# A change to a kernel

A Trainium2 kernel in Tile. Each change is traced through the code before it is run; then its result is given, and at the end why.

## The inputs

From the reference program:

~~~python
kernel_name = 'mk_conv_attn_hybrid_d2_conv_nchw256_1e4387'
~~~

The reference program's inputs, by name, type and shape:

~~~text
x: float32 [4, 256, 64, 64]
L0_conv_w_off: float32 [27, 256, 3, 3]
L0_conv_b_off: float32 [27]
L0_conv_w_conv: float32 [256, 256, 3, 3]
L1_attn_gamma: float32 [256]
L1_attn_beta: float32 [256]
L1_attn_Wq: float32 [256, 256]
L1_attn_Wk: float32 [256, 256]
L1_attn_Wv: float32 [256, 256]
L1_attn_Wg: float32 [256, 256]
L1_attn_bg: float32 [256]
L1_attn_Wo: float32 [256, 256]
L1_attn_bo: float32 [256]
L1_ffn_router_w: float32 [8, 256]
L1_ffn_w1: float32 [8, 256, 256]
L1_ffn_b1: float32 [8, 256]
L1_ffn_w2: float32 [8, 256, 256]
L1_ffn_b2: float32 [8, 256]
~~~

## The kernel

This version passes the check below. Parts that the changes do not touch are left out, as marked.

~~~python
import math
from contextlib import ExitStack
import concourse.bass as bass
import concourse.tile as tile
from concourse import mybir
from concourse.masks import make_identity
from concourse._compat import with_exitstack
F32 = mybir.dt.float32
I32 = mybir.dt.int32
AF = mybir.ActivationFunctionType
ALU = mybir.AluOpType
AX = mybir.AxisListType
PSUM = bass.MemoryType.PSUM
DRAM = bass.MemoryType.DRAM
P = 128
B, C, H, W = 4, 256, 64, 64
HW = H * W
NCH = C // P
K2 = 9
NR = HW // P
NOFF = 3 * K2
TH, TW = H + 2, W + 3
HEADS, DHEAD = 8, 32
NE = 8
BLK = 512
NT = BLK // P
RB = BLK // W
# ... lines 28 to 33 stand in the diff
    ctx: ExitStack,
    tc: tile.TileContext,
    x: bass.AP,
    w_off: bass.AP,
    b_off: bass.AP,
    w_conv: bass.AP,
    gamma: bass.AP,
    beta: bass.AP,
    wq: bass.AP,
    wk: bass.AP,
    wv: bass.AP,
    wg: bass.AP,
    bg: bass.AP,
    wo: bass.AP,
    bo: bass.AP,
    router_w: bass.AP,
    w1: bass.AP,
    b1: bass.AP,
    w2: bass.AP,
    b2: bass.AP,
    out: bass.AP,
):
    nc = tc.nc
    V, S, T, G = nc.vector, nc.scalar, nc.tensor, nc.gpsimd
    const = ctx.enter_context(tc.tile_pool(name="const", bufs=1))
    dram = ctx.enter_context(tc.tile_pool(name="dram", bufs=1, space=DRAM))
    ident = const.tile([P, P], F32, name="ident")
    make_identity(nc, ident)
    nhalf = const.tile([P, 4], F32, name="nhalf")
    G.memset(nhalf, -0.5)
    def block_diagonal(name, size, value):
        m = const.tile([P, P], F32, name=name)
        mv = m.rearrange("p (g s) -> p g s", s=size)
        G.memset(m, value)
        G.affine_select(
            out=mv, in_=mv, compare_op=ALU.is_ge, fill=0.0, base=0,
            pattern=[[-size, P // size], [0, size]], channel_multiplier=1,
        )
        G.affine_select(
            out=mv, in_=mv, compare_op=ALU.is_ge, fill=0.0, base=size - 1,
            pattern=[[size, P // size], [0, size]], channel_multiplier=-1,
        )
        return m
    group_mean = block_diagonal("group_mean", GROUP, 1.0 / GROUP)
    head_sum = block_diagonal("head_sum", DHEAD, 1.0)
    def per_channel(ap, name):
        t = const.tile([P, NCH], F32, name=name)
        with nc.allow_non_contiguous_dma(reason="a small vector, one element per partition"):
            nc.sync.dma_start(t, ap.rearrange("(ch p) -> p ch", p=P))
        return t
    gamma_c = per_channel(gamma, "gamma_c")
    beta_c = per_channel(beta, "beta_c")
    bg_c = per_channel(bg, "bg_c")
    def load_weight(pool, ap, name):
        t = pool.tile([P, NCH, ap.shape[1]], F32, name=name)
        nc.sync.dma_start(t, ap.rearrange("(ch p) o -> p ch o", p=P))
        return t
    def rstd_of(pool, var, n, name):
        ve = pool.tile([P, n], F32, name=f"{name}_ve", tag=f"ve{n}")
        V.tensor_scalar(ve, var, EPS, None, ALU.add)
        r = pool.tile([P, n], F32, name=f"{name}_rstd", tag=f"rstd{n}")
        G.tensor_tensor(r, ve, nhalf[:, :n], ALU.pow)
        return r
    def layernorm(pool, dst, src, name):
        st = pool.tile([P, NT, V.BN_STATS_DIM], F32, name=f"{name}_st", tag="ln_st")
        mv = pool.tile([P, NT, V.BN_AGGR_DIM], F32, name=f"{name}_mv", tag="ln_mv")
        for i in range(NT):
            V.bn_stats(st[:, i, :], src[:, i, :])
            V.bn_aggr(mv[:, i, :], st[:, i, :])
        r = rstd_of(pool, mv[:, :, 1], NT, name)
        for i in range(NT):
            V.tensor_scalar(
                dst[:, i, :], src[:, i, :], mv[:, i, 0:1], r[:, i : i + 1],
                ALU.subtract, ALU.mult,
            )
    tables = [dram.tile([TH * TW, 2 * C], F32, name=f"table{b}") for b in range(B)]
    t1 = [
        [dram.tile([BLK, C], F32, name=f"t1_{b}_{j}") for j in range(NBLK)]
        for b in range(B)
    ]
    with ExitStack() as actx:
        aw = actx.enter_context(tc.tile_pool(name="a_w", bufs=1))
        ax = actx.enter_context(tc.tile_pool(name="a_x", bufs=2))
        apad = actx.enter_context(tc.tile_pool(name="a_pad", bufs=2))
        ap_ = actx.enter_context(tc.tile_pool(name="a_params", bufs=2))
        atmp = actx.enter_context(tc.tile_pool(name="a_tmp", bufs=1))
        ag = actx.enter_context(tc.tile_pool(name="a_gather", bufs=8))
        asm = actx.enter_context(tc.tile_pool(name="a_sm", bufs=5))
        ast = actx.enter_context(tc.tile_pool(name="a_stage", bufs=2))
        ps_tp = actx.enter_context(tc.tile_pool(name="ps_tp", bufs=4, space=PSUM))
        ps_om = actx.enter_context(tc.tile_pool(name="ps_om", bufs=2, space=PSUM))
        ps_acc = actx.enter_context(tc.tile_pool(name="ps_acc", bufs=2, space=PSUM))
        xraw = {}
        def load_image(b):
            t = ax.tile([P, NCH, HW], F32, name=f"xraw{b}", tag="xraw")
            for ch in range(NCH):
                for h in range(2):
                    cols = slice(h * HW // 2, (h + 1) * HW // 2)
# ... lines 132 to 140 left out
        nc.sync.dma_start(boff_sb, b_off.unsqueeze(1))
        wconv_sb = aw.tile([P, NCH, K2, C], F32, name="wconv_sb")
        nc.sync.dma_start(wconv_sb, w_conv.rearrange("(ch p) k o -> p ch k o", p=P))
        zeros = aw.tile([P, 4 * C], F32, name="zeros")
        G.memset(zeros, 0.0)
        for b in range(B):
            tv = tables[b].rearrange("(y x) (two c) -> y x two c", x=TW, two=2)
            zv = zeros.rearrange("p (a two c) -> p a two c", a=2, two=2)
            nc.sync.dma_start(tv[0, 1 : W + 1, 0, :], zeros[:W, :C])
            nc.sync.dma_start(tv[H, 1 : W + 1, 1, :], zeros[:W, :C])
# ... lines 151 to 155 left out
        gi = atmp.tile([P, 2, NR, K2], I32, name="gi", tag="ki32")
        for half in range(2):
            ps = slice(half * 64, half * 64 + 64)
            G.iota(gi[ps, 0], pattern=[[2, NR], [0, K2]], base=half - 1, channel_multiplier=0)
            G.iota(gi[ps, 1], pattern=[[0, NR], [0, K2]], base=-1, channel_multiplier=1)
        V.tensor_copy(grid, gi)
        ti = atmp.tile([P, 2, NR, K2], I32, name="ti", tag="ki32")
        G.iota(ti[:, 0], pattern=[[0, NR], [1, 3], [0, 3]], base=0, channel_multiplier=0)
        G.iota(ti[:, 1], pattern=[[0, NR], [0, 3], [1, 3]], base=0, channel_multiplier=0)
        V.tensor_copy(taps, ti)
        def prepare(b):
            xr = xraw[b]
            st = asm.tile([P, NCH, NBLK, V.BN_STATS_DIM], F32, name=f"gst{b}", tag="gst", bufs=1)
            mv = asm.tile([P, NCH, V.BN_AGGR_DIM], F32, name=f"gmv{b}", tag="gmv")
            for ch in range(NCH):
                for j in range(NBLK):
                    V.bn_stats(st[:, ch, j, :], xr[:, ch, j * BLK : (j + 1) * BLK])
                V.bn_aggr(mv[:, ch, :], st[:, ch].rearrange("p j s -> p (j s)"))
            pm = ps_om.tile([P, NCH], F32, name=f"pm{b}", tag="om")
            T.matmul(pm, group_mean, mv[:, :, 0], start=True, stop=True)
# ... lines 176 to 178 left out
            V.tensor_tensor(dv, mv[:, :, 0], gm, ALU.subtract)
            V.tensor_tensor(dv, dv, dv, ALU.mult)
            V.tensor_tensor(dv, dv, mv[:, :, 1], ALU.add)
            pv = ps_om.tile([P, NCH], F32, name=f"pv{b}", tag="om")
            T.matmul(pv, group_mean, dv, start=True, stop=True)
# ... lines 184 to 187 left out
            for q in range(NBLK):
# ... lines 189 to 197 left out
                for ch in range(NCH):
                    V.tensor_scalar(
                        xs[:, ch, lo - y0 : hi - y0, 1 : W + 1], xrv[:, ch, lo:hi],
                        gm[:, ch : ch + 1], rs[:, ch : ch + 1], ALU.subtract, ALU.mult,
                    )
                xc = apad.tile([P, NCH, BLK], F32, name=f"xc{b}_{q}", tag="xc")
                for ch in range(NCH):
                    V.tensor_scalar(
                        xc[:, ch, :], xr[:, ch, q * BLK : (q + 1) * BLK],
                        gm[:, ch : ch + 1], rs[:, ch : ch + 1], ALU.subtract, ALU.mult,
                    )
                zt = ast.tile([P, NT, C], F32, name=f"zt{b}_{q}", tag="zt")
                for i in range(NT):
                    tp = ps_tp.tile([P, C], F32, name=f"tpx{b}_{q}_{i}", tag="tp")
                    for ch in range(NCH):
                        T.transpose(
                            tp[:, ch * P : (ch + 1) * P], xc[:, ch, i * P : (i + 1) * P], ident
                        )
                    S.copy(zt[:, i, :], tp)
# ... lines 217 to 223 left out
                po = ps_om.tile([NOFF, BLK], F32, name=f"po{b}_{q}", tag="om")
                for n in range(NCH * K2):
                    ch, k = divmod(n, K2)
                    ki, kj = divmod(k, 3)
                    T.matmul(
                        po, woff_sb[:, ch, k, :], xs[:, ch, ki : ki + RB, kj : kj + W],
                        start=(n == 0), stop=(n == NCH * K2 - 1),
                    )
                oc = asm.tile([NOFF, BLK], F32, name=f"oc{b}_{q}", tag="oc", bufs=2)
                S.activation(oc, po, AF.Identity, bias=boff_sb)
                pt = ps_tp.tile([P, NT, NOFF], F32, name=f"pt{b}_{q}", tag="tp")
                for i in range(NT):
                    T.transpose(
                        pt[:, i, :], oc[:, i * P : (i + 1) * P], ident[:NOFF, :NOFF]
                    )
                V.tensor_copy(om[:, q * NT : (q + 1) * NT, :], pt)
                yield
            shape = [P, 2, NR, K2]
            pos = atmp.tile(shape, F32, name=f"pos{b}", tag="pos")
            V.tensor_tensor(
                pos,
                om[:, :, : 2 * K2].rearrange("p r (k two) -> p two r k", two=2),
                grid, ALU.add,
            )
            V.tensor_tensor(pos, pos, taps, ALU.add)
            V.tensor_scalar(pos, pos, -1.0, float(H), ALU.max, ALU.min)
            pi = atmp.tile(shape, I32, name=f"pi{b}", tag="ki32")
            V.tensor_copy(pi, pos)
# ... lines 252 to 254 left out
            V.tensor_tensor(over, p0, pos, ALU.is_gt)
            V.tensor_tensor(p0, p0, over, ALU.subtract)
            lo = atmp.tile(shape, F32, name=f"lo{b}", tag="over")
            V.tensor_tensor(lo, pos, p0, ALU.subtract)
            hi = atmp.tile(shape, F32, name=f"hi{b}", tag="pos")
            V.tensor_scalar(hi, lo, -1.0, 1.0, ALU.mult, ALU.add)
            idx = ap_.tile([P, NR, K2], I32, name=f"idx{b}", tag="idx")
            V.tensor_scalar(
                p0[:, 0], p0[:, 0], float(TW), float(TW + 1), ALU.mult, ALU.add
            )
            V.tensor_tensor(idx, p0[:, 0], p0[:, 1], ALU.add)
            mask = atmp.tile([P, NR, K2], F32, name=f"mask{b}", tag="mask")
            S.activation(mask, om[:, :, 2 * K2 :], AF.Sigmoid)
            V.tensor_tensor(hi[:, 0], hi[:, 0], mask, ALU.mult)
            V.tensor_tensor(lo[:, 0], lo[:, 0], mask, ALU.mult)
            wts = ap_.tile([P, 4, NR, K2], F32, name=f"wts{b}", tag="wts")
            for c, (wy, wx) in enumerate(((hi, hi), (lo, hi), (hi, lo), (lo, lo))):
                V.tensor_tensor(wts[:, c], wy[:, 0], wx[:, 1], ALU.mult)
            params[b] = idx, wts
        params = {}
        def sample(b):
            xr = xraw[b]
            idx, wts = params[b]
            for r in range(NR):
                acc = ps_acc.tile([P, C], F32, name=f"acc{b}_{r}", tag="acc")
                for ch in range(NCH):
                    T.matmul(
                        acc[:, ch * P : (ch + 1) * P],
                        xr[:, ch, r * P : (r + 1) * P], ident,
                        start=(ch == 0), stop=False,
                    )
                for k in range(K2):
                    g = ag.tile([P, 4 * C], F32, name=f"g{b}_{r}_{k}", tag="g")
                    G.indirect_dma_start(
                        out=g, out_offset=None, in_=tables[b],
                        in_offset=bass.IndirectOffsetOnAxis(ap=idx[:, r, k : k + 1], axis=0),
                    )
                    s = asm.tile([P, C], F32, name=f"s{b}_{r}_{k}", tag="s")
                    S.activation(s, g[:, :C], AF.Copy, scale=wts[:, 0, r, k : k + 1])
                    for c in range(1, 4):
                        V.scalar_tensor_tensor(
                            s, g[:, c * C : (c + 1) * C], wts[:, c, r, k : k + 1], s,
                            ALU.mult, ALU.add,
                        )
                    tp = ps_tp.tile([P, C], F32, name=f"tps{b}_{r}_{k}", tag="tp")
                    for ch in range(NCH):
                        T.transpose(
                            tp[:, ch * P : (ch + 1) * P], s[:, ch * P : (ch + 1) * P], ident
                        )
                    sT = asm.tile([P, C], F32, name=f"sT{b}_{r}_{k}", tag="sT")
                    S.copy(sT, tp)
                    for ch in range(NCH):
                        T.matmul(
# ... lines 308 to 310 left out
                if r % NT == 0:
                    o = ast.tile([P, NT, C], F32, name=f"o{b}_{r}", tag="o")
                V.tensor_copy(o[:, r % NT, :], acc)
                if r % NT == NT - 1:
                    nc.sync.dma_start(
                        t1[b][r // NT].rearrange("(t p) c -> p t c", p=P), o
                    )
                    yield
        for _ in prepare(0):
            pass
        for b in range(B):
            following = iter(())
            if b + 1 < B:
# ... lines 324 to 329 left out
    state_pool = ctx.enter_context(tc.tile_pool(name="state", bufs=1))
    state = [
        [state_pool.tile([P, BLK * C // P], F32, name=f"st{b}_{j}") for j in range(NBLK)]
        for b in range(B)
    ]
    def channel_major(b, j):
        return state[b][j].rearrange("p (ch n) -> p ch n", ch=NCH)
    def token_major(b, j):
        return state[b][j].rearrange("p (t c) -> p t c", c=C)
    def transpose_in(psum_pool, src, name):
        for ch in range(NCH):
            tp = psum_pool.tile([P, BLK], F32, name=f"{name}_{ch}", tag="tp")
            for i in range(NT):
                T.transpose(
                    tp[:, i * P : (i + 1) * P], src[:, i, ch * P : (ch + 1) * P], ident
                )
            yield ch, tp
    att_pool = ctx.enter_context(tc.tile_pool(name="att", bufs=1))
    att = att_pool.tile([P, NCH, B, B], F32, name="att")
    def project(psum_pool, w, src, ch, name):
        ps = psum_pool.tile([P, BLK], F32, name=name, tag="mm")
        for ci in range(NCH):
            T.matmul(
                ps, w[:, ci, ch * P : (ch + 1) * P], src[:, ci, :],
                start=(ci == 0), stop=(ci == NCH - 1),
            )
        return ps
    with ExitStack() as bctx:
        bw = bctx.enter_context(tc.tile_pool(name="b_w", bufs=1))
        bt = bctx.enter_context(tc.tile_pool(name="b_t", bufs=3))
        bs = bctx.enter_context(tc.tile_pool(name="b_s", bufs=2))
        bqk = bctx.enter_context(tc.tile_pool(name="b_qk", bufs=2 * B + 3))
        ps_tp = bctx.enter_context(tc.tile_pool(name="ps_tpb", bufs=3, space=PSUM))
        ps_mm = bctx.enter_context(tc.tile_pool(name="ps_mmb", bufs=4, space=PSUM))
        wq_sb = load_weight(bw, wq, "wq_sb")
        wk_sb = load_weight(bw, wk, "wk_sb")
        parts = bw.tile([P, NCH, B * B, NBLK], F32, name="parts")
        for j in range(NBLK):
            qs, ks = [], []
            for b in range(B):
                t = bt.tile([P, NT, C], F32, name=f"bt{b}_{j}", tag="t")
                nc.sync.dma_start(t, t1[b][j].rearrange("(t p) c -> p t c", p=P))
                layernorm(bs, t, t, f"l1_{b}_{j}")
                layernorm(bs, t, t, f"l2_{b}_{j}")
                mn = channel_major(b, j)
                for ch, tp in transpose_in(ps_tp, t, f"tpb{b}_{j}"):
                    S.activation(
                        mn[:, ch, :], tp, AF.Identity,
                        scale=gamma_c[:, ch : ch + 1], bias=beta_c[:, ch : ch + 1],
                    )
                q = bqk.tile([P, NCH, BLK], F32, name=f"q{b}_{j}", tag="qk")
                k = bqk.tile([P, NCH, BLK], F32, name=f"k{b}_{j}", tag="qk")
                for w, dst, n in ((wq_sb, q, "q"), (wk_sb, k, "k")):
                    for ch in range(NCH):
                        S.copy(dst[:, ch, :], project(ps_mm, w, mn, ch, f"p{n}{b}_{j}_{ch}"))
                qs.append(q)
                ks.append(k)
            for s_ in range(B):
                for t_ in range(B):
                    for ch in range(NCH):
                        junk = bs.tile([P, BLK], F32, name=f"junk{s_}{t_}{ch}_{j}", tag="junk")
                        V.scalar_tensor_tensor(
                            junk, qs[s_][:, ch, :], 1.0, ks[t_][:, ch, :],
                            ALU.mult, ALU.mult,
                            accum_out=parts[:, ch, s_ * B + t_, j : j + 1],
                        )
        per_ch = bw.tile([P, NCH, B * B], F32, name="per_ch")
        V.tensor_reduce(per_ch, parts, AX.X, ALU.add)
        pl = ps_mm.tile([P, NCH * B * B], F32, name="pl", tag="mm")
        T.matmul(pl, head_sum, per_ch.rearrange("p ch n -> p (ch n)"), start=True, stop=True)
        rows = NCH * B
        lg = bw.tile([P, rows, B], F32, name="lg")
        V.tensor_scalar(lg, pl.rearrange("p (r t) -> p r t", t=B), ATT_SCALE, None, ALU.mult)
        mx = bw.tile([P, rows], F32, name="mx")
        V.tensor_reduce(mx, lg, AX.X, ALU.max)
        V.tensor_tensor(
            lg, lg, mx.unsqueeze(2).to_broadcast([P, rows, B]), ALU.subtract
        )
        S.activation(lg, lg, AF.Exp)
        V.tensor_reduce(mx, lg, AX.X, ALU.add)
        V.reciprocal(mx, mx)
        V.tensor_tensor(
# ... lines 412 to 430 stand in the diff
                for ch in range(NCH):
# ... lines 432 to 574 stand in the diff
                        :, j * BLK : (j + 1) * BLK
                    ],
                    oT,
                )
def kernel(**inputs):
    import numpy as np
    import concourse.bacc as bacc
    from concourse.bass_utils import run_bass_kernel_spmd
    a = {n: np.asarray(v) for n, v in inputs.items()}
    laid = {
        "x": a["x"],
        "w_off": a["L0_conv_w_off"].transpose(1, 2, 3, 0).reshape(C, K2, NOFF),
        "b_off": a["L0_conv_b_off"],
        "w_conv": a["L0_conv_w_conv"].transpose(1, 2, 3, 0).reshape(C, K2, C),
        "gamma": a["L1_attn_gamma"],
        "beta": a["L1_attn_beta"],
        "wq": a["L1_attn_Wq"],
        "wk": a["L1_attn_Wk"],
        "wv": a["L1_attn_Wv"],
        "wg": a["L1_attn_Wg"],
        "bg": a["L1_attn_bg"],
        "wo": a["L1_attn_Wo"],
        "bo": a["L1_attn_bo"],
        "router_w": a["L1_ffn_router_w"].T,
        "w1": a["L1_ffn_w1"],
        "b1": a["L1_ffn_b1"].T,
        "w2": a["L1_ffn_w2"],
        "b2": a["L1_ffn_b2"],
    }
    nc = bacc.Bacc("TRN2", target_bir_lowering=False, num_devices=1)
    arrays, args = {}, []
    for name, v in laid.items():
        v = np.ascontiguousarray(v)
        arrays[f"in_{name}"] = v
        args.append(
            nc.dram_tensor(f"in_{name}", v.shape, mybir.dt.from_np(v.dtype), kind="ExternalInput").ap()
        )
    args.append(nc.dram_tensor("out_0", (B, C, H, W), F32, kind="ExternalOutput").ap())
    with tile.TileContext(nc) as tc:
        conv_attn_moe_kernel(tc, *args)
    r = run_bass_kernel_spmd(nc, [arrays], core_ids=[0])
    return r.results[0]["out_0"]
~~~

## The check

Each version is built for the chip and then run in the instruction-level simulator with its race detector on. The run must end, and the outputs must be finite and agree with the reference within bounds. A version can fail by a data race, a semaphore race, a deadlock, NaN or inf, wrong values, a read of memory that it has not written, or a refusal by the build. The simulator fills memory that was never written with NaN and refuses most reads of bytes that still belong to an earlier tile. Tile gives a tile its slot at its first write; tiles of one tag take their slots in the order in which the code first writes them, while other ready work may be reordered; a deadlock over slots is found when the kernel is built.

## Change 1, to the kernel above

~~~diff
--- before.py
+++ after.py
@@ -28,6 +28,9 @@
 NBLK = HW // BLK
 GROUP = 8
 EPS = 1e-5
+CAP = B * HW
+NTILE = (2 * CAP + NE * (BLK - 1)) // BLK
+NG = B * NT
 ATT_SCALE = 1.0 / math.sqrt(DHEAD) / math.sqrt(HW)
 @with_exitstack
 def conv_attn_moe_kernel(
@@ -412,19 +415,167 @@
             att.rearrange("p ch s t -> p (ch s) t"), lg,
             mx.unsqueeze(2).to_broadcast([P, rows, B]), ALU.mult,
         )
+    xs_rows = dram.tile([NE * CAP + BLK, C], F32, name="xs_rows")
+    ys_rows = dram.tile([NE * CAP + BLK, C], F32, name="ys_rows")
+    route_pool = ctx.enter_context(tc.tile_pool(name="route", bufs=1))
+    slots = route_pool.tile([P, NBLK, 2, NG], I32, name="slots")
+    gates = route_pool.tile([P, NBLK, 2, NG], F32, name="gates")
+    rank_i = route_pool.tile([P, NE], I32, name="rank_i")
+    G.iota(rank_i, pattern=[[-1, NE]], base=NE, channel_multiplier=0)
+    rank = route_pool.tile([P, NE], F32, name="rank")
+    V.tensor_copy(rank, rank_i)
+    base0_i = route_pool.tile([P, NE], I32, name="base0_i")
+    G.iota(base0_i, pattern=[[CAP, NE]], base=0, channel_multiplier=0)
+    base0 = route_pool.tile([P, NE], F32, name="base0")
+    V.tensor_copy(base0, base0_i)
+    ones = route_pool.tile([P, P], F32, name="ones")
+    G.memset(ones, 1.0)
+    earlier = route_pool.tile([P, P], F32, name="earlier")
+    G.memset(earlier, 1.0)
+    G.affine_select(
+        out=earlier, in_=earlier, compare_op=ALU.is_gt, fill=0.0, base=0,
+        pattern=[[1, P]], channel_multiplier=-1,
+    )
+    def over_experts(ap):
+        return ap.unsqueeze(2).to_broadcast([P, NG, NE])
+    def over_tiles(ap):
+        return ap.unsqueeze(1).to_broadcast([P, NG, NE])
+    def first_max(pool, lg, name, which):
+        m = pool.tile([P, NG], F32, name=f"m{which}_{name}", tag=f"top_m{which}")
+        V.tensor_reduce(m, lg, AX.X, ALU.max)
+        oh = pool.tile([P, NG, NE], F32, name=f"oh{which}_{name}", tag=f"top_oh{which}")
+        V.tensor_tensor(oh, lg, over_experts(m), ALU.is_equal)
+        V.tensor_tensor(oh, oh, over_tiles(rank), ALU.mult)
+        mr = pool.tile([P, NG], F32, name=f"mr{which}_{name}", tag="top_mr")
+        V.tensor_reduce(mr, oh, AX.X, ALU.max)
+        V.tensor_tensor(oh, oh, over_experts(mr), ALU.is_equal)
+        return m, oh
+    base = base0
     with ExitStack() as bctx:
         bw = bctx.enter_context(tc.tile_pool(name="d_w", bufs=1))
         bt = bctx.enter_context(tc.tile_pool(name="d_t", bufs=2))
-        bv = bctx.enter_context(tc.tile_pool(name="d_v", bufs=B + 2))
-        ps_mm = bctx.enter_context(tc.tile_pool(name="ps_mmd", bufs=4, space=PSUM))
-        ps_o = bctx.enter_context(tc.tile_pool(name="ps_od", bufs=3, space=PSUM))
+        bv = bctx.enter_context(tc.tile_pool(name="d_v", bufs=B + 1))
+        bu = bctx.enter_context(tc.tile_pool(name="d_u", bufs=B))
+        bs = bctx.enter_context(tc.tile_pool(name="d_s", bufs=2))
+        ps_mm = bctx.enter_context(tc.tile_pool(name="ps_mmd", bufs=2, space=PSUM))
+        ps_o = bctx.enter_context(tc.tile_pool(name="ps_od", bufs=2, space=PSUM))
+        ps_tp = bctx.enter_context(tc.tile_pool(name="ps_tpd", bufs=2, space=PSUM))
+        ps_s = bctx.enter_context(tc.tile_pool(name="ps_sd", bufs=2, space=PSUM))
         wv_sb = load_weight(bw, wv, "wv_sb")
         wg_sb = load_weight(bw, wg, "wg_sb")
         wo_sb = load_weight(bw, wo, "wo_sb")
+        rw_sb = load_weight(bw, router_w, "rw_sb")
         bo_sb = bw.tile([P, C], F32, name="bo_sb")
         nc.sync.dma_start(bo_sb, bo.partition_broadcast(P))
+        def mixed(b, j, vs):
+            t = bt.tile([P, NT, C], F32, name=f"dt{b}_{j}", tag="t")
+            nc.sync.dma_start(t, t1[b][j].rearrange("(t p) c -> p t c", p=P))
+            G.tensor_tensor(t, t, bo_sb.unsqueeze(1).to_broadcast([P, NT, C]), ALU.add)
+            mn = channel_major(b, j)
+            g = bt.tile([P, NCH, BLK], F32, name=f"gate{b}_{j}", tag="g", bufs=1)
+            o = bt.tile([P, NCH, BLK], F32, name=f"mix{b}_{j}", tag="o")
+            for ch in range(NCH):
+                S.activation(
+                    g[:, ch, :], project(ps_mm, wg_sb, mn, ch, f"pg{b}_{j}_{ch}"),
+                    AF.Sigmoid, bias=bg_c[:, ch : ch + 1],
+                )
+                V.tensor_scalar(
+                    o[:, ch, :], vs[0][:, ch, :], att[:, ch, b, 0:1], None, ALU.mult
+                )
+                for t_ in range(1, B):
+                    V.scalar_tensor_tensor(
+                        o[:, ch, :], vs[t_][:, ch, :], att[:, ch, b, t_ : t_ + 1],
+                        o[:, ch, :], ALU.mult, ALU.add,
+                    )
+                V.tensor_tensor(o[:, ch, :], o[:, ch, :], g[:, ch, :], ALU.mult)
+            t2 = token_major(b, j)
+            for i in range(0, NT, 2):
+                po = ps_o.tile([P, 2, C], F32, name=f"po{b}_{j}_{i}", tag="po")
+                for n in range(2):
+                    for ch in range(NCH):
+                        T.matmul(
+                            po[:, n, :], o[:, ch, (i + n) * P : (i + n + 1) * P],
+                            wo_sb[:, ch, :], start=(ch == 0), stop=(ch == NCH - 1),
+                        )
+                V.tensor_tensor(t2[:, i : i + 2, :], po, t[:, i : i + 2, :], ALU.add)
+        def route(j, base):
+            us = []
+            pl = ps_s.tile([P, NG, NE], F32, name=f"pl{j}", tag="small")
+            for b in range(B):
+                t2 = token_major(b, j)
+                u = bu.tile([P, NT, C], F32, name=f"u{b}_{j}", tag="u")
+                layernorm(bs, u, t2, f"l3_{b}_{j}")
+                G.tensor_tensor(t2, t2, u, ALU.add)
+                uT = bt.tile([P, NCH, BLK], F32, name=f"uT{b}_{j}", tag="uT", bufs=1)
+                for ch, tp in transpose_in(ps_tp, u, f"tpu{b}_{j}"):
+                    S.copy(uT[:, ch, :], tp)
+                pr = ps_s.tile([NE, BLK], F32, name=f"pr{b}_{j}", tag="small")
+                for ch in range(NCH):
+                    T.matmul(
+                        pr, rw_sb[:, ch, :], uT[:, ch, :],
+                        start=(ch == 0), stop=(ch == NCH - 1),
+                    )
+                lT = bs.tile([NE, BLK], F32, name=f"lT{b}_{j}", tag="lT", bufs=1)
+                S.copy(lT, pr)
+                for i in range(NT):
+                    T.transpose(
+                        pl[:, b * NT + i, :], lT[:, i * P : (i + 1) * P], ident[:NE, :NE]
+                    )
+                us.append(u)
+            lg = bs.tile([P, NG, NE], F32, name=f"lg{j}", tag="lg", bufs=1)
+            V.tensor_copy(lg, pl)
+            m1, oh1 = first_max(bs, lg, f"{j}", 1)
+            V.scalar_tensor_tensor(lg, oh1, -3.0e38, lg, ALU.mult, ALU.add)
+            m2, oh2 = first_max(bs, lg, f"{j}", 2)
+            dl = bs.tile([P, NG], F32, name=f"dl{j}", tag="dl")
+            V.tensor_tensor(dl, m1, m2, ALU.subtract)
+            S.activation(gates[:, j, 0], dl, AF.Sigmoid)
+            S.activation(gates[:, j, 1], dl, AF.Sigmoid, scale=-1.0)
+            c = bs.tile([P, NG, NE], F32, name=f"c{j}", tag="c", bufs=1)
+            V.tensor_tensor(c, oh1, oh2, ALU.add)
+            steps = [c]
+            ex = bs.tile([P, NG + 1, NE], F32, name=f"ex{j}", tag="ex", bufs=1)
+            V.memset(ex[:, 0, :], 0.0)
+            d = 1
+            while d < NG:
+                if 2 * d < NG:
+                    to = bs.tile([P, NG, NE], F32, name=f"pf{j}_{d}", tag="pf", bufs=2)
+                else:
+                    to = ex[:, 1:, :]
+                V.tensor_copy(to[:, :d, :], steps[-1][:, :d, :])
+                V.tensor_tensor(
+                    to[:, d:, :], steps[-1][:, d:, :], steps[-1][:, : NG - d, :], ALU.add
+                )
+                steps.append(to)
+                d *= 2
+            pp = ps_s.tile([P, NG + 1, NE], F32, name=f"pp{j}", tag="small")
+            T.matmul(pp, ones, ex, start=True, stop=False)
+            T.matmul(pp[:, :NG, :], earlier, c, start=False, stop=True)
+            pos = bs.tile([P, NG, NE], F32, name=f"pos{j}", tag="lg", bufs=1)
+            V.tensor_tensor(pos, pp[:, :NG, :], over_tiles(base), ALU.add)
+            after = bs.tile([P, NE], F32, name=f"base{j}", tag="base")
+            V.tensor_tensor(after, pp[:, NG, :], base, ALU.add)
+            for k, oh in enumerate((oh1, oh2)):
+                V.tensor_tensor(oh, oh, pos, ALU.mult)
+                row = bs.tile([P, NG], F32, name=f"row{j}_{k}", tag="row")
+                V.tensor_reduce(row, oh, AX.X, ALU.add)
+                V.tensor_copy(slots[:, j, k], row)
+            for b in range(B):
+                for i in range(NT):
+                    for k in range(2):
+                        n = b * NT + i
+                        s = G.indirect_dma_start(
+                            out=xs_rows,
+                            out_offset=bass.IndirectOffsetOnAxis(
+                                ap=slots[:, j, k, n : n + 1], axis=0
+                            ),
+                            in_=us[b][:, i, :], in_offset=None,
+                        )
+                        tc.declare_no_dep(s.ins, group="scatter", reason="disjoint rows")
+                        tc.add_to_no_dep_group("scatter", s.ins)
+            return after
         for j in range(NBLK):
-            vs, gs = [], []
+            vs = []
             for b in range(B):
                 mn = channel_major(b, j)
                 v = bv.tile([P, NCH, BLK], F32, name=f"v{b}_{j}", tag="v")
@@ -432,143 +583,127 @@
                     S.copy(v[:, ch, :], project(ps_mm, wv_sb, mn, ch, f"pv{b}_{j}_{ch}"))
                 vs.append(v)
             for b in range(B):
-                t = bt.tile([P, NT, C], F32, name=f"dt{b}_{j}", tag="t")
-                nc.sync.dma_start(t, t1[b][j].rearrange("(t p) c -> p t c", p=P))
-                G.tensor_tensor(
-                    t, t, bo_sb.unsqueeze(1).to_broadcast([P, NT, C]), ALU.add
-                )
-                mn = channel_major(b, j)
-                g = bt.tile([P, NCH, BLK], F32, name=f"gate{b}_{j}", tag="g")
-                o = bt.tile([P, NCH, BLK], F32, name=f"mix{b}_{j}", tag="o")
-                for ch in range(NCH):
-                    S.activation(
-                        g[:, ch, :], project(ps_mm, wg_sb, mn, ch, f"pg{b}_{j}_{ch}"),
-                        AF.Sigmoid, bias=bg_c[:, ch : ch + 1],
-                    )
-                    V.tensor_scalar(
-                        o[:, ch, :], vs[0][:, ch, :], att[:, ch, b, 0:1], None, ALU.mult
-                    )
-                    for t_ in range(1, B):
-                        V.scalar_tensor_tensor(
-                            o[:, ch, :], vs[t_][:, ch, :], att[:, ch, b, t_ : t_ + 1],
-                            o[:, ch, :], ALU.mult, ALU.add,
-                        )
-                    V.tensor_tensor(o[:, ch, :], o[:, ch, :], g[:, ch, :], ALU.mult)
-                t2 = token_major(b, j)
-                for i in range(0, NT, 2):
-                    po = ps_o.tile([P, 2, C], F32, name=f"po{b}_{j}_{i}", tag="po")
-                    for n in range(2):
-                        for ch in range(NCH):
-                            T.matmul(
-                                po[:, n, :], o[:, ch, (i + n) * P : (i + n + 1) * P],
-                                wo_sb[:, ch, :], start=(ch == 0), stop=(ch == NCH - 1),
-                            )
-                    V.tensor_tensor(t2[:, i : i + 2, :], po, t[:, i : i + 2, :], ALU.add)
-    mw = ctx.enter_context(tc.tile_pool(name="m_w", bufs=1))
-    mt = ctx.enter_context(tc.tile_pool(name="m_t", bufs=2))
-    ms = ctx.enter_context(tc.tile_pool(name="m_s", bufs=2))
-    ps_tp = ctx.enter_context(tc.tile_pool(name="ps_tpm", bufs=2, space=PSUM))
+                mixed(b, j, vs)
+            base = route(j, base)
+        V.tensor_tensor(base, base, base0, ALU.subtract)
+        nt = route_pool.tile([P, NE], I32, name="nt")
+        V.tensor_scalar(base, base, float(BLK - 1), None, ALU.add)
+        V.tensor_copy(nt, base)
+        V.tensor_single_scalar(nt, nt, BLK.bit_length() - 1, ALU.arith_shift_right)
+    plan = ctx.enter_context(tc.tile_pool(name="plan", bufs=1))
+    ntf = plan.tile([P, NE], F32, name="ntf")
+    V.tensor_copy(ntf, nt)
+    cum = plan.tile([P, NE], F32, name="cum")
+    V.tensor_copy(cum[:, 0:1], ntf[:, 0:1])
+    for e in range(1, NE):
+        V.tensor_tensor(
+            cum[:, e : e + 1], cum[:, e - 1 : e], ntf[:, e : e + 1], ALU.add
+        )
+    tile_i = plan.tile([P, NTILE], I32, name="tile_i")
+    G.iota(tile_i, pattern=[[1, NTILE]], base=0, channel_multiplier=0)
+    tile_f = plan.tile([P, NTILE], F32, name="tile_f")
+    V.tensor_copy(tile_f, tile_i)
+    past = plan.tile([P, NTILE, NE], F32, name="past")
+    V.tensor_tensor(
+        past, tile_f.unsqueeze(2).to_broadcast([P, NTILE, NE]),
+        cum.unsqueeze(1).to_broadcast([P, NTILE, NE]), ALU.is_ge,
+    )
+    ef = plan.tile([P, NTILE], F32, name="ef")
+    V.tensor_reduce(ef, past, AX.X, ALU.add)
+    V.tensor_tensor(
+        past, past, ntf.unsqueeze(1).to_broadcast([P, NTILE, NE]), ALU.mult
+    )
+    off = plan.tile([P, NTILE], F32, name="off")
+    V.tensor_reduce(off, past, AX.X, ALU.add)
+    V.tensor_tensor(off, tile_f, off, ALU.subtract)
+    V.tensor_scalar(off, off, float(BLK), None, ALU.mult)
+    V.scalar_tensor_tensor(off, ef, float(CAP), off, ALU.mult, ALU.add)
+    V.tensor_scalar(off, off, float(NE * CAP), None, ALU.min)
+    V.tensor_scalar(ef, ef, float(NE - 1), None, ALU.min)
+    tile_row = plan.tile([P, NTILE], I32, name="tile_row")
+    V.tensor_copy(tile_row, off)
+    tile_e = plan.tile([P, NTILE], I32, name="tile_e")
+    V.tensor_copy(tile_e, ef)
+    mw = ctx.enter_context(tc.tile_pool(name="m_w", bufs=3))
+    mt = ctx.enter_context(tc.tile_pool(name="m_t", bufs=3))
+    mg = ctx.enter_context(tc.tile_pool(name="m_g", bufs=8))
+    ps_tp = ctx.enter_context(tc.tile_pool(name="ps_tpm", bufs=3, space=PSUM))
     ps_h = ctx.enter_context(tc.tile_pool(name="ps_hm", bufs=2, space=PSUM))
     ps_y = ctx.enter_context(tc.tile_pool(name="ps_ym", bufs=3, space=PSUM))
-    ps_s = ctx.enter_context(tc.tile_pool(name="ps_sm", bufs=1, space=PSUM))
-    rw_sb = load_weight(mw, router_w, "rw_sb")
-    w1_sb = mw.tile([P, NE, NCH, C], F32, name="w1_sb")
-    w2_sb = mw.tile([P, NE, NCH, C], F32, name="w2_sb")
-    b1_sb = load_weight(mw, b1, "b1_sb")
-    b2_sb = mw.tile([NE, C], F32, name="b2_sb")
-    nc.sync.dma_start(b2_sb, b2)
-    for e in range(NE):
+    def fetch(q):
+        e = nc.sync.value_load(tile_e[0:1, q : q + 1], min_val=0, max_val=NE - 1)
+        row = nc.sync.value_load(tile_row[0:1, q : q + 1], min_val=0, max_val=NE * CAP)
+        xt = mt.tile([P, NT, C], F32, name=f"xt{q}", tag="xt")
+        nc.sync.dma_start(
+            xt, xs_rows[bass.ds(row, BLK)].rearrange("(t p) c -> p t c", p=P)
+        )
+        w1_sb = mw.tile([P, NCH, C], F32, name=f"w1_{q}", tag="w1")
+        w2_sb = mw.tile([P, NCH, C], F32, name=f"w2_{q}", tag="w2")
         for w, dst in ((w1, w1_sb), (w2, w2_sb)):
-            nc.sync.dma_start(dst[:, e], w[e].rearrange("(ch p) o -> p ch o", p=P))
-    rank_i = mw.tile([P, NT, NE], I32, name="rank_i")
-    G.iota(rank_i, pattern=[[0, NT], [-1, NE]], base=NE, channel_multiplier=0)
-    rank = mw.tile([P, NT, NE], F32, name="rank")
-    V.tensor_copy(rank, rank_i)
-    def bc(ap):
-        return ap.unsqueeze(2).to_broadcast([P, NT, NE])
-    def first_max(lg, name):
-        m = ms.tile([P, NT], F32, name=f"m_{name}", tag="top_m")
-        V.tensor_reduce(m, lg, AX.X, ALU.max)
-        oh = ms.tile([P, NT, NE], F32, name=f"oh_{name}", tag=f"top_oh{name[0]}")
-        V.tensor_tensor(oh, lg, bc(m), ALU.is_equal)
-        V.tensor_tensor(oh, oh, rank, ALU.mult)
-        mr = ms.tile([P, NT], F32, name=f"mr_{name}", tag="top_mr")
-        V.tensor_reduce(mr, oh, AX.X, ALU.max)
-        V.tensor_tensor(oh, oh, bc(mr), ALU.is_equal)
-        return m, oh
+            nc.sync.dma_start(
+                dst, w[bass.ds(e, 1)].rearrange("e (ch p) o -> p (e ch) o", p=P)
+            )
+        b1_sb = mw.tile([P, NCH, 1], F32, name=f"b1_{q}", tag="b1")
+        with nc.allow_non_contiguous_dma(reason="a small vector, one element per partition"):
+            nc.sync.dma_start(
+                b1_sb, b1.rearrange("(ch p) e -> p ch e", p=P)[:, :, bass.ds(e, 1)]
+            )
+        b2_sb = mw.tile([P, C], F32, name=f"b2_{q}", tag="b2")
+        nc.sync.dma_start(b2_sb, b2[bass.ds(e, 1)].to_broadcast([P, C]))
+        return row, xt, w1_sb, w2_sb, b1_sb, b2_sb
+    def expert(q, row, xt, w1_sb, w2_sb, b1_sb, b2_sb):
+        xT = mt.tile([P, NCH, BLK], F32, name=f"xT{q}", tag="xT", bufs=2)
+        for ch, tp in transpose_in(ps_tp, xt, f"tpx{q}"):
+            V.tensor_copy(xT[:, ch, :], tp)
+        hT = mt.tile([P, NCH, BLK], F32, name=f"hT{q}", tag="hT", bufs=2)
+        for f in range(NCH):
+            ph = ps_h.tile([P, BLK], F32, name=f"ph{q}_{f}", tag="h")
+            for ch in range(NCH):
+                T.matmul(
+                    ph, w1_sb[:, ch, f * P : (f + 1) * P], xT[:, ch, :],
+                    start=(ch == 0), stop=(ch == NCH - 1),
+                )
+            S.activation(hT[:, f, :], ph, AF.Gelu, bias=b1_sb[:, f])
+        y = mt.tile([P, NT, C], F32, name=f"y{q}", tag="y", bufs=2)
+        for i in range(0, NT, 2):
+            py = ps_y.tile([P, 2, C], F32, name=f"py{q}_{i}", tag="y")
+            for n in range(2):
+                for f in range(NCH):
+                    T.matmul(
+                        py[:, n, :], hT[:, f, (i + n) * P : (i + n + 1) * P],
+                        w2_sb[:, f, :], start=(f == 0), stop=(f == NCH - 1),
+                    )
+            V.tensor_tensor(
+                y[:, i : i + 2, :], py, b2_sb.unsqueeze(1).to_broadcast([P, 2, C]), ALU.add
+            )
+        nc.sync.dma_start(
+            ys_rows[bass.ds(row, BLK)].rearrange("(t p) c -> p t c", p=P), y
+        )
+    with tc.manual_schedule(engines={nc.sync.engine}):
+        fetched = [fetch(q) for q in range(2)]
+        for q in range(NTILE):
+            if q + 2 < NTILE:
+                fetched.append(fetch(q + 2))
+            expert(q, *fetched[q])
     for j in range(NBLK):
         for b in range(B):
-            n_ = f"{b}_{j}"
-            t2 = token_major(b, j)
-            u = mt.tile([P, NT, C], F32, name=f"u{n_}", tag="u")
-            layernorm(ms, u, t2, f"l3_{n_}")
-            uT = mt.tile([P, NCH, BLK], F32, name=f"uT{n_}", tag="uT")
-            for ch, tp in transpose_in(ps_tp, u, f"tpu{n_}"):
-                V.tensor_copy(uT[:, ch, :], tp)
-            pr = ps_s.tile([NE, BLK], F32, name=f"pr{n_}", tag="small")
-            for ch in range(NCH):
-                T.matmul(
-                    pr, rw_sb[:, ch, :], uT[:, ch, :], start=(ch == 0), stop=(ch == NCH - 1)
-                )
-            lT = ms.tile([NE, BLK], F32, name=f"lT{n_}", tag="lT")
-            V.tensor_copy(lT, pr)
-            pl = ps_s.tile([P, NT, NE], F32, name=f"pl{n_}", tag="small")
+            r = token_major(b, j)
             for i in range(NT):
-                T.transpose(pl[:, i, :], lT[:, i * P : (i + 1) * P], ident[:NE, :NE])
-            lg = ms.tile([P, NT, NE], F32, name=f"lg{n_}", tag="lg")
-            V.tensor_copy(lg, pl)
-            m1, oh1 = first_max(lg, f"1_{n_}")
-            V.scalar_tensor_tensor(lg, oh1, -3.0e38, lg, ALU.mult, ALU.add)
-            m2, oh2 = first_max(lg, f"2_{n_}")
-            dl = ms.tile([P, NT], F32, name=f"dl{n_}", tag="dl")
-            V.tensor_tensor(dl, m1, m2, ALU.subtract)
-            g1 = ms.tile([P, NT], F32, name=f"g1{n_}", tag="g1")
-            g2 = ms.tile([P, NT], F32, name=f"g2{n_}", tag="g2")
-            S.activation(g1, dl, AF.Sigmoid)
-            S.activation(g2, dl, AF.Sigmoid, scale=-1.0)
-            comb = ms.tile([P, NT, NE], F32, name=f"comb{n_}", tag="comb")
-            V.tensor_tensor(oh1, oh1, bc(g1), ALU.mult)
-            V.tensor_tensor(oh2, oh2, bc(g2), ALU.mult)
-            V.tensor_tensor(comb, oh1, oh2, ALU.add)
-            pc = ps_s.tile([NE, BLK], F32, name=f"pc{n_}", tag="small")
-            for i in range(NT):
-                T.transpose(pc[:, i * P : (i + 1) * P], comb[:, i, :], ident)
-            cT = ms.tile([NE, BLK], F32, name=f"cT{n_}", tag="cT")
-            V.tensor_copy(cT, pc)
-            for i in range(0, NT, 2):
-                py = ps_y.tile([P, 2, C], F32, name=f"pb{n_}_{i}", tag="y")
-                for n in range(2):
-                    T.matmul(
-                        py[:, n, :], cT[:, (i + n) * P : (i + n + 1) * P], b2_sb,
-                        start=True, stop=True,
-                    )
-                V.tensor_tensor(u[:, i : i + 2, :], py, u[:, i : i + 2, :], ALU.add)
-            for e in range(NE):
-                hT = mt.tile([P, NCH, BLK], F32, name=f"hT{n_}_{e}", tag="hT")
-                for f in range(NCH):
-                    ph = ps_h.tile([P, BLK], F32, name=f"ph{n_}_{e}_{f}", tag="h")
-                    for ch in range(NCH):
-                        T.matmul(
-                            ph, w1_sb[:, e, ch, f * P : (f + 1) * P], uT[:, ch, :],
-                            start=(ch == 0), stop=(ch == NCH - 1),
-                        )
-                    S.activation(hT[:, f, :], ph, AF.Gelu, bias=b1_sb[:, f, e : e + 1])
-                for i in range(0, NT, 2):
-                    py = ps_y.tile([P, 2, C], F32, name=f"py{n_}_{e}_{i}", tag="y")
-                    for n in range(2):
-                        for f in range(NCH):
-                            T.matmul(
-                                py[:, n, :], hT[:, f, (i + n) * P : (i + n + 1) * P],
-                                w2_sb[:, e, f, :], start=(f == 0), stop=(f == NCH - 1),
-                            )
-                    for n in range(2):
-                        V.scalar_tensor_tensor(
-                            u[:, i + n, :], py[:, n, :], comb[:, i + n, e : e + 1],
-                            u[:, i + n, :], ALU.mult, ALU.add,
-                        )
-            V.tensor_tensor(u, u, t2, ALU.add)
-            for ch, tp in transpose_in(ps_tp, u, f"tpo{n_}"):
-                oT = mt.tile([P, BLK], F32, name=f"oT{n_}_{ch}", tag="oT")
+                n = b * NT + i
+                for k in range(2):
+                    yk = mg.tile([P, C], F32, name=f"yk{b}_{j}_{i}_{k}", tag="yk")
+                    G.indirect_dma_start(
+                        out=yk, out_offset=None, in_=ys_rows,
+                        in_offset=bass.IndirectOffsetOnAxis(
+                            ap=slots[:, j, k, n : n + 1], axis=0
+                        ),
+                    )
+                    V.scalar_tensor_tensor(
+                        r[:, i, :], yk, gates[:, j, k, n : n + 1], r[:, i, :],
+                        ALU.mult, ALU.add,
+                    )
+            for ch, tp in transpose_in(ps_tp, r, f"tpo{b}_{j}"):
+                oT = mt.tile([P, BLK], F32, name=f"oT{b}_{j}_{ch}", tag="oT")
                 S.copy(oT, tp)
                 nc.sync.dma_start(
                     out[b, ch * P : (ch + 1) * P].rearrange("p h w -> p (h w)")[
~~~

### Trace

1. The hunks in order.
- Hunk 1: constants. `CAP` = 4·4096 = 16384, `NTILE` = (32768 + 8·511)//512 = 36856//512 = 71, `NG` = 16.
- Hunk 2a: DRAM tiles `xs_rows`, `ys_rows` [131584, 256]; pool `route` with `slots`, `gates`, `rank`, `base0`, `ones`, `earlier`.
- Hunk 2b: phase D pools. `d_v` has 5 slots, `d_u` 4, `d_s` 2. PSUM pools `ps_mmd`, `ps_od`, `ps_tpd`, `ps_sd` have 2 slots each.
- Hunk 2c: `mixed` is the old body, with tag `g` at `bufs=1`. `route` holds the router, top-2, prefix sums (tags `small`, `lg`, `pf`, `ex`, `base`) and the scatter into `xs_rows`.
- Hunk 3a: `nt`, and pool `plan` giving `tile_row` and `tile_e`.
- Hunk 3b: pools `m_w`, `m_t`, `m_g`; PSUM 3+2+3; `fetch` and `expert` with register offsets under `manual_schedule`.
- Hunk 3c: gathers from `ys_rows` into the `state` tiles, then the output transposes.

2. PSUM space in phase D. `mm` [128,512] fp32, `po` [128,2,256], `tp` [128,512] and `pr` [8,512] are each 2 KiB. `pp` is 17·8·4 = 544 B. That makes 2+2+2+2 = 8 banks, the earlier pools having closed. The last phase takes 3+2+3 = 8 banks. Both fit.

3. SBUF in phase D, per partition.
- `state`: 32 × 4 KiB = 128 KiB. `const`, `att` and `route` add about 4 KiB.
- `d_w`: 3×2 + 1 KiB, plus 64 B, about 7 KiB.
- `d_t`: `t` 8, `g` 4, `o` 8, `uT` 4 = 24 KiB.
- `d_v` 20 KiB, `d_u` 16 KiB.
- `d_s`: `lT` 2, `oh1` 1, `oh2` 1, `lg` 0.5, `c` 0.5, `ex` 0.53, `pf` 1, small tags about 1, so about 7.5 KiB.
- The total is near 206.5 KiB against roughly 208 usable.

In bytes the exact items are 131072 + 24576 + 20480 + 16384 + 7232 = 199744. `const` and `att` add 1704, `route` 3232 and `d_s` about 7800, for about 212480. The limit is about 212,800, so about 300 B remain before per-tag padding. The sum fits narrowly, and padding leaves some chance of a refusal.

4. Tag `small`, 2 slots: can `pl`, created first, starve the `pr` tiles? The order of first writes for j=0 is `pr0_0` (matmul), then `pl0` (transpose, b=0), `pr1_0`, `pr2_0`, `pr3_0`, `pp0`.
- `pr0_0` takes slot A and `pl0` takes slot B.
- `S.copy(lT, pr)` frees A for each following `pr`.
- `lT` (`bufs=1`) is freed by the transposes into `pl`, which already holds B.
- `pp0` takes A after `pr3_0`.
- For j=1, `pr0_1` and `pl1` need only the readers of `pl0` and `pp0`, all earlier in the code.

No cycle arises. `pl` is written only by transposes in disjoint columns and never accumulates.

5. Other tags.
- `pos` shares `lg` (`bufs=1`). The last reader of `lg` is in `first_max(..., 2)`, which does not need `pos`.
- `pf`: d=1 takes slot 0 and d=2 slot 1. d=4 needs d=1 released, and its last reader is the d=2 step. d=8 writes `ex[:, 1:, :]`.
- `base`: two slots; `base{j}` reads `base{j-1}`, so both are live at once and two slots are enough.
- `u`: four live tiles in four slots, released by the scatters of the same j.

6. Prefix and positions. `ex[:, 0, :]` is zeroed and rows 1..16 hold the inclusive scan. `T.matmul(pp, ones, ex, start=True)` writes 136 columns and sets their bits. `T.matmul(pp[:, :NG, :], earlier, c, start=False)` adds on 128 of them. `earlier` keeps entries with column − partition > 0, so output token m counts the tokens k < m. The rows `e·CAP + count` are unique and stay below 131072, exact in fp32. A token picks an expert at most once, so a count never passes 16384. The `no_dep` claim of disjoint rows holds, and indices are unique within each DMA.

7. Residual. `G.tensor_tensor(t2, t2, u, ALU.add)` follows the layernorm's reads of `t2`. The final loop adds gate × (expert output + `b2`), which equals the old sum. Both GpSimd operands are in SBUF.

8. Who writes `xs_rows` before `fetch` reads it? The only writer is the scatter with `out=xs_rows`. It writes 2·16384 = 32768 rows in all, rows e·CAP to e·CAP + n_e − 1 for each expert. No memset or zero DMA touches the tile; `zeros` belongs to the closed pool `a_w`.

9. What does `fetch` read? `xs_rows[bass.ds(row, BLK)]` always reads 512 rows. `nt` = (n_e + 511) >> 9. Take n_0 = 4100: `nt` = 9, and q=8 reads rows 4096..4607, of which only 4096..4099 were written. Any expert whose count is not a multiple of 512 gives such a tile.

10. Is an unwritten read certain whatever the data? Σ nt ≤ 71. If every count is a multiple of 512, Σ nt = 64. Then q=64..70 have `ef` = 8, and `off` is clamped by `ALU.min` to `NE * CAP` = 131072. Rows 131072..131583 are never written. Otherwise a partial tile exists as in step 9. So some `fetch` reads unwritten rows on every input.

11. What the read becomes. The simulator fills never-written memory with NaN, and `xs_rows` here holds no bytes of an earlier tile. The DMA therefore reads NaN rows as its source for `xt`. If they reach `xt`, `T.transpose(tp[...], src[:, i, ch*P:(ch+1)*P], ident)` takes them. The Trainium skill, "TensorE: Matmul & The Clock Gate", describes a transpose as a matmul against identity. If it is evaluated arithmetically, NaN·0 spreads over the 128 tokens of the block, valid tokens included, and reaches `out` through `yk`. If values are moved exactly, NaN stays in the padding columns of `xT`, `ph`, `hT` and the padding rows of `py`, `y` and `ys_rows`. The gathers use only valid `slots` rows, so the output would be finite. In both cases NaN is on the way, and the check lists a read of unwritten memory as a failure.

12. Remaining places.
- `fetch` runs two tiles ahead. Tags `xt`, `w1`, `w2`, `b1`, `b2` have 3 slots. `fetch(3)` needs tile 0 released by `expert(0)`, whose compute precedes it, and whose store is issued before it on the sync queue, so no cycle forms.
- Spare tiles all store to rows 131072 and up of the one tile `ys_rows`, which Tile tracks, and no `no_dep` covers those stores.
- `value_load` is called 142 times on one engine, with `row` live until its store. The Trainium skill does not say how many registers that may take.
- The final phase's SBUF: about 133 + `plan` 4 + `m_w` 15 + `m_t` 42 + `m_g` 8, about 202 KiB, more than 5 KiB under the limit.

13. Weighing. The build risks are the SBUF margin in step 3 and the registers in step 12; both are possible but not shown. The read of never-written `xs_rows` rows is certain on every schedule and input. It should first show as NaN entering `xt` and the expert transposes and matmuls. A report of an uninitialised read is the next likeliest form, and a pass needs the NaN to stay unseen in the padding rows. The forecast is failure by NaN.

Verdict before the run: it produces NaN or inf (chance of passing: 24 in 100).

### Result

The version produced NaN or inf.

~~~text
NonfiniteError: xs_rows_24046 has 41472 nan elements, 31.640625%
~~~

## Trying a fix

Steps 8 and 9 found it: `xs_rows` has only the scatters as writers. One `fetch` covers 512·256 = 131072 elements, so 41472 NaN, 31.640625%, are exactly 162 unwritten rows beside 350 routed ones. The rows need zeros before any scatter; all 257 blocks, since counts are data.

~~~diff
--- before.py
+++ after.py
@@ -147,4 +147,9 @@
         zeros = aw.tile([P, 4 * C], F32, name="zeros")
         G.memset(zeros, 0.0)
+        xs_rows = dram.tile([NE * CAP + BLK, C], F32, name="xs_rows")
+        for n in range(NE * CAP // BLK + 1):
+            nc.sync.dma_start(
+                xs_rows[n * BLK : (n + 1) * BLK].rearrange("(p t) c -> p (t c)", p=P), zeros
+            )
         for b in range(B):
             tv = tables[b].rearrange("(y x) (two c) -> y x two c", x=TW, two=2)
@@ -416,5 +421,4 @@
             mx.unsqueeze(2).to_broadcast([P, rows, B]), ALU.mult,
         )
-    xs_rows = dram.tile([NE * CAP + BLK, C], F32, name="xs_rows")
     ys_rows = dram.tile([NE * CAP + BLK, C], F32, name="ys_rows")
     route_pool = ctx.enter_context(tc.tile_pool(name="route", bufs=1))
~~~

257 stores of 512 rows cover all 131584 rows, so partial and spare tiles read finite values, and no SBUF is added. The scatters are exempt only among themselves, so each should still wait for the zero stores; a race there is the main new risk. Gathers from the partly written `ys_rows` name written rows only, but a check over the whole tile could still object. The long-running rest has not been seen to finish, which keeps the forecast moderate. Chance of passing: 73 in 100.

The patched version passed the check.

The run confirms that zero-filled `xs_rows` lets the whole kernel finish within bounds; it was not run on a chip. The patch cures the fault but fills more than is read. "The rows need zeros before any scatter; all 257 blocks" is too strong: only the rows from each count to the end of its last block, and the spare block where a spare tile reads it, need them, and a fill of those could follow `route`. Given up: scatters also wait for the fill. No second place needs mending.

## Why change 1 failed

The rule comes from the check: memory that was never written holds NaN, and a plain DMA load of it, as in `fetch`, fails, whether or not a later gather uses the rows. A load of fixed size must therefore find every row of its block written, padding included. Before the change no such block existed: each expert took `uT`, written in full.

Harm on a chip is not settled (not run). The gathers take only `slots` rows, so stale padding matters only if the transpose mixes tokens. The Trainium skill, "TensorE: Matmul & The Clock Gate", describes it as a matmul with identity.

The trace in hindsight. Steps 8 to 10 decided it. The message shows step 9's partial tile; step 10's spare tile would be entirely NaN.

The failing run had already reached the simulator, which settles the SBUF margin of step 3 and the register doubt of step 12. Step 3's rounded total was low: its own byte sum, 212480, is 207.5 KiB and not 206.5, because `const`, `att` and `route` take 4936 B, nearer 5 KiB than 4. Step 11's two transpose cases were moot for the verdict, since the report names `xs_rows` itself. The pass of the patched version bears out the prefix sums of step 6 and the residual of step 7 within the bounds of the check.

To carry over. When a scatter fills a DRAM buffer by data-dependent counts and a later load reads it in fixed-size blocks, check who writes the rows between each count and the block end, and the block that spare tiles are clamped to.
